# A change to a kernel

A Trainium2 kernel in raw Bass. Each change is traced through the code before it is run; then its result is given, and at the end why.

## The inputs

The reference program's inputs, by name, type and shape:

~~~text
x: float32 [1, 1024, 128]
cond_1024: float32 [1, 128]
ctx_1024: float32 [1, 6404, 128]
L0_xcond_q_mu: float32 [1, 1, 128]
L0_xcond_q_logsig: float32 [1, 1, 128]
L0_xcond_lnkv_g: float32 [128]
L0_xcond_lnkv_b: float32 [128]
L0_xcond_lnq_g: float32 [128]
L0_xcond_lnq_b: float32 [128]
L0_xcond_lnm_g: float32 [128]
L0_xcond_lnm_b: float32 [128]
L0_xcond_lnp_g: float32 [128]
L0_xcond_lnp_b: float32 [128]
L0_xcond_wk: float32 [128, 128]
L0_xcond_bk: float32 [128]
L0_xcond_wv: float32 [128, 128]
L0_xcond_bv: float32 [128]
L0_xcond_wq: float32 [128, 128]
L0_xcond_bq: float32 [128]
L0_xcond_wu: float32 [128, 128]
L0_xcond_bu: float32 [128]
L0_xcond_w1: float32 [128, 128]
L0_xcond_b1: float32 [128]
L0_xcond_w2: float32 [128, 128]
L0_xcond_b2: float32 [128]
L0_ffn_ln1_w: float32 [128]
L0_ffn_ln1_b: float32 [128]
L0_ffn_q_w: float32 [128, 128]
L0_ffn_q_b: float32 [128]
L0_ffn_k_w: float32 [128, 128]
L0_ffn_k_b: float32 [128]
L0_ffn_v_w: float32 [128, 128]
L0_ffn_v_b: float32 [128]
L0_ffn_o_w: float32 [128, 128]
L0_ffn_o_b: float32 [128]
L0_ffn_ln2_w: float32 [128]
L0_ffn_ln2_b: float32 [128]
L0_ffn_router_w: float32 [128, 16]
L0_ffn_fc1_w: float32 [16, 128, 512]
L0_ffn_fc1_b: float32 [16, 512]
L0_ffn_fc2_w: float32 [16, 512, 128]
L0_ffn_fc2_b: float32 [16, 128]
L1_xcond_ln1_w: float32 [128]
L1_xcond_ln1_b: float32 [128]
L1_xcond_ln2_w: float32 [128]
L1_xcond_ln2_b: float32 [128]
L1_xcond_Wq: float32 [1024, 128]
L1_xcond_Wkv: float32 [2048, 128]
L1_xcond_Wo: float32 [128, 1024]
L1_ffn_rW1: float32 [128, 256]
L1_ffn_rb1: float32 [256]
L1_ffn_rW2: float32 [256, 4]
L1_ffn_rb2: float32 [4]
L1_ffn_We1: float32 [4, 128, 512]
L1_ffn_be1: float32 [4, 512]
L1_ffn_We2: float32 [4, 512, 128]
L1_ffn_be2: float32 [4, 128]
~~~

## The kernel

This version passes the check below. Parts that the changes do not touch are left out, as marked.

~~~python
import concourse.bass as bass
from concourse import mybir
from contextlib import ExitStack
F32 = mybir.dt.float32
F32R = mybir.dt.float32r
BF16 = mybir.dt.bfloat16
U32 = mybir.dt.uint32
ALU = mybir.AluOpType
ACT = mybir.ActivationFunctionType
AX = mybir.AxisListType.X
ds = bass.ds
P = 128
D = 128
TOKENS = 1024
TT = TOKENS // P
CTX = 6404
# ... lines 17 to 26 left out
GROUP = 4
# ... lines 28 to 53 left out
class Signal:
    def __init__(self, sem):
        self.sem, self.total = sem, 0
    def at(self, n):
        return self.total + n
    def link(self, engine, instruction):
        self.total += 1
        instruction.then_inc(self.sem, 1)
        engine.wait_ge(self.sem, self.total)
# ... lines 63 to 118 left out
def norms_and_clears(k, once, twice, turned, queries_by_row, keys_by_row, values, zeros, mask, peaks):
    S = {name: k.sig("norms_" + name) for name in ("scaled", "rooted", "cleared", "normed", "turned", "kept", "hidden")}
    step = k.sig("norm_step")
    mean, variance, root = k.moments[:, 0:TT, 0], k.moments[:, 0:TT, 1], k.stat
    with k.nc.Block() as block:
        @block.vector
        def _(v):
# ... lines 126 to 131 left out
            v.tensor_scalar(root[:, 0, 0:TT], variance, 1.0 + EPS, EPS * EPS, ALU.mult, ALU.add).then_inc(S["scaled"].sem, 1)
            v.tensor_scalar(root[:, 1, 0:TT], variance, EPS, None, ALU.add).then_inc(S["scaled"].sem, 1)
# ... lines 134 to 161 left out
        def _(pool):
            pool.wait_ge(S["scaled"].sem, S["scaled"].at(1))
            pool.tensor_tensor(k.stat[:, 2, 0:TT], root[:, 0, 0:TT], k.half[:, 0:TT], ALU.pow).then_inc(S["rooted"].sem, 1)
            pool.memset(values[:], 0.0).then_inc(S["cleared"].sem, 1)
            pool.wait_ge(S["scaled"].sem, S["scaled"].at(2))
# ... lines 167 to 172 left out
def transpose_rows(k, src, dst, gain=None, shift=None):
    turned, kept = k.sig("turned"), k.sig("turned_kept")
    with k.nc.Block() as block:
# ... lines 176 to 188 left out
        def _(act):
            act.wait_ge(turned.sem, turned.at(TT))
            if gain is None:
                act.activation(dst[:, 512:1024], k.ps[:, 1, :], ACT.Copy).then_inc(kept.sem, 1)
# ... lines 193 to 214 left out
RING = 3
def slot_attention(k, A):
# ... lines 217 to 219 left out
    S = {name: k.sig("slot_" + name) for name in (
        "constants", "columns", "rows", "squares", "x", "varied", "rooted", "shifted", "normed", "turned", "kept", "keys", "high",
        "low", "scaled", "biases", "bias_kept", "transposed", "arranged", "combined", "combined_kept", "sigma", "x_varied",
        "x_rooted", "x_normed", "spread", "made", "q_varied", "q_rooted", "q_normed", "q_turned", "q_kept", "q_made", "q_high",
        "q_low", "scored", "largest", "bias", "expd", "copied", "inverted", "subbed", "weighed", "weighed_high",
        "valued", "added", "cleared", "counted", "summed", "vsum", "biased", "rows_biased", "updated", "rows_made", "m_varied", "m_rooted",
# ... lines 226 to 234 left out
    def wait(engine, name, n):
        if n > 0:
            engine.wait_ge(S[name].sem, n)
# ... lines 238 to 241 left out
    with ExitStack() as ctx:
        sb = lambda name, shape, dtype=F32: k.sb(name, shape, dtype, ctx=ctx)
        k_high = sb("k_high", [P, CTX], F32R)
        k_low = sb("k_low", [P, CTX], F32R)
# ... lines 246 to 250 left out
        update = sb("slots_update", [P, TOKENS])
        q_high = sb("q_high", [P, TOKENS], F32R)
        q_low = sb("q_low", [P, TOKENS], F32R)
        probs = sb("slot_probs", [P, RING, TOKENS])
# ... lines 255 to 282 left out
        with nc.Block() as block:
# ... lines 284 to 306 left out
            def _(pe):
# ... lines 308 to 314 left out
                def project(n):
                    wait(pe, "kept", n + 1)
                    wait(pe, "low", n - 1)
# ... lines 318 to 331 left out
                def transpose_values():
                    wait(pe, "scaled", 2)
# ... lines 334 to 346 left out
                def score(it, i):
# ... lines 348 to 352 left out
                    if it == 0 and i % PREP == 0:
                        wait(pe, "low", i // PREP + 1)
# ... lines 355 to 375 left out
                for n in range(PIECES):
# ... lines 377 to 384 left out
                    if n == 1:
                        wait(pe, "scaled", 1)
# ... lines 387 to 392 left out
                for h in range(2):
                    wait(pe, "low", PIECES)
# ... lines 395 to 429 left out
            def _(act):
# ... lines 431 to 454 left out
                def exponential(it, i):
# ... lines 456 to 461 left out
                    wait(act, "added", g - RING + 1)
# ... lines 463 to 479 left out
                for it in range(ITERATIONS):
# ... lines 481 to 484 left out
                    wait(act, "added", (it + 1) * N)
# ... lines 486 to 498 left out
            def _(v):
# ... lines 500 to 519 left out
                    done("low", v.scalar_tensor_tensor(out=k_low[:, at], in0=key_banks[n % 2][:, 0:width_of(n)], scalar=bias[:],
                                                       in1=k_high[:, at].bitcast(F32), op0=ALU.add, op1=ALU.subtract))
# ... lines 522 to 546 left out
                def bound(it, i):
# ... lines 548 to 550 left out
                    wait(v, "largest", g + 1)
                    done("bias", v.tensor_scalar(small[0:n, r, 1:2], small[0:n, r, 0:1], -SLOT_SCALE, None, ALU.mult))
                def subtract(it, i):
                    g, n, r = it * N + i, rows_of_tile(i), i % RING
                    wait(v, "copied", g + 1)
                    wait(v, "added", g - RING + 1)
# ... lines 557 to 562 left out
                        done("scaled", v.tensor_scalar(to[:], k.square(name), k.col("L0_xcond_lnkv_g"), None, ALU.mult))
# ... lines 564 to 608 left out
                for it in range(ITERATIONS):
# ... lines 610 to 616 left out
                    if it == 0:
                        wait(v, "summed", 1)
# ... lines 619 to 652 left out
            def _(pool):
# ... lines 654 to 659 left out
                def weigh(it, i):
                    g, n, r = it * N + i, rows_of_tile(i), i % RING
                    wait(pool, "inverted", g + 1)
                    wait(pool, "added", g - RING + 1)
# ... lines 664 to 721 left out
def causal_parts(k, xaT, spare, context, queries_by_row, keys_by_row, values, zeros, mask, peaks, sent):
    nc = k.nc
    S = {name: k.sig("parts_" + name) for name in ("laid", "projected", "whole", "high", "low", "zeroed")}
    scale = 0
    with nc.Block() as block:
# ... lines 727 to 752 left out
        def _(v):
            v.wait_ge(S["laid"].sem, S["laid"].at(3))
            for n, half in enumerate(halves):
# ... lines 756 to 760 left out
                v.tensor_tensor(values[:, half, :, 0:HD0], by_head(k.ps[:, half, 2 * D:3 * D]),
                                by_head(k.row("L0_ffn_v_b").unsqueeze(1).to_broadcast([P, 4, D])),
                                ALU.add).then_inc(S["low"].sem, 1)
                for m, (whole, rows, high, low) in enumerate(((context, queries_by_row, HIGH, MIXED),
                                                              (spare, keys_by_row, HIGH, OTHER))):
                    v.wait_ge(S["high"].sem, S["high"].at(2 * n + m + 1))
                    v.tensor_tensor(rows[:, half, :, low:low + HD0], by_head(whole[:, half, :]),
                                    rows[:, half, :, high:high + HD0].bitcast(F32),
                                    ALU.subtract).then_inc(S["low"].sem, 1)
            v.wait_ge(S["low"].sem, S["low"].at(6))
        @block.scalar
        def _(act):
            act.wait_ge(S["laid"].sem, S["laid"].at(3))
            for n, half in enumerate(halves):
                for m, (whole, rows, other) in enumerate(((context, queries_by_row, OTHER),
# ... lines 776 to 779 left out
                    act.activation(flat(rows[:, half, :, other:other + HD0]), source,
                                   ACT.Copy).then_inc(S["high"].sem, 1)
# ... lines 782 to 788 left out
    order = [("queries", 0), ("keys", 0)] + [("fill", 0) + f for f in fills] + [("shift", 0)]
# ... lines 790 to 810 left out
def causal_attention(k, hidden, xaT, spare, context, sent):
    nc = k.nc
    with ExitStack() as ctx:
# ... lines 814 to 819 left out
        probs = k.sb("causal_probs", [P, 3, GROUP, TOKENS], ctx=ctx)
# ... lines 821 to 825 left out
        peak = k.sb("causal_peaks", [P, TT, GROUP], ctx=ctx)
        norms_and_clears(k, hidden, spare, xaT, queries_by_row, keys_by_row, values, zeros, mask, peaks)
        causal_parts(k, xaT, spare, context, queries_by_row, keys_by_row, values, zeros, mask, peaks, sent)
        S = {name: k.sig("causal_" + name, True) for name in (
            "made", "taken_vector", "taken_scalar", "piece", "peaked", "negated", "selected", "added", "kept",
            "inverted")}
        ring = [k.ps[:, 2 * n:2 * n + 2, :] for n in range(SLOTS)]
        out = k.ps[:, 6:8, :]
        order = causal_order()
# ... lines 835 to 847 left out
        def wait(engine, name, n):
            if n > 0:
                engine.wait_ge(S[name].sem, S[name].at(n))
        def slot(unit):
            return ring[place[unit] % SLOTS]
        def wait_taken(engine, unit):
            wait(engine, *taken[unit])
        def wait_made(engine, unit):
            wait(engine, "made", place[unit] + 1)
        with nc.Block() as block:
            @block.tensor
            def _(pe):
# ... lines 860 to 869 left out
                def score(unit, g, j, a, b, pair):
                    for n in range(2):
                        h = slice(PART * (2 * pair + n), PART * (2 * pair + n) + USED)
                        last = pe.matmul(slot(unit)[:, n, 0:b - a], keys[g % 2][h, j * P:(j + 1) * P],
                                         queries[g % 2][h, j * P + a:j * P + b], start=True, stop=True)
                    last.then_inc(S["made"].sem, 1)
                def add(g, j):
# ... lines 877 to 880 left out
                    for bank in range(j // 4, 2):
                        a, b = max(j * P, bank * 512), bank * 512 + 512
                        for h in range(GROUP):
                            last = pe.matmul(out[PART * h:PART * h + PART, bank, a - bank * 512:512],
                                             values[:, j, g * GROUP + h, :], probs[:, j % 3, h, a - j * P:b - j * P],
                                             start=j == 0, stop=j == 4 * bank + 3)
                    last.then_inc(S["added"].sem, 1)
                for unit in order:
# ... lines 889 to 905 left out
                    elif kind == "shift":
                        wait(pe, "negated", g + 1)
# ... lines 908 to 916 left out
            def _(v):
                def fill(unit, g, t, a, b, pair):
# ... lines 919 to 921 left out
                    if whole:
                        last = v.reduce_max(peaks[:, t, heads(pair), a // 512], slot(unit)[:, :, 0:whole], axis=AX)
                    if diagonal:
# ... lines 925 to 927 left out
                        for n in range(2):
                            last = v.tensor_tensor_reduce(
                                out=masked[:, 2 * (turn % 4) + n, :], in0=slot(unit)[:, n, whole:whole + P], in1=mask[:], scale=1.0,
# ... lines 931 to 933 left out
                def negate(g):
                    wait(v, *taken[by_vector[[n for n, u in enumerate(by_vector) if u[:2] == ("fill", g)][-1]]])
                    v.reduce_max(peak[:], peaks[:], axis=AX).then_inc(S["peaked"].sem, 1)
                    wait(v, "peaked", g + 1)
                    v.tensor_scalar(queries_by_row[:, :, group_columns(g), ONE], peak[:], -1.0, None,
                                    ALU.mult).then_inc(S["negated"].sem, 1)
                def back(unit, g):
                    wait_made(v, unit)
                    rows = slot(unit).rearrange("p b (t h c) -> p (b t) h c", t=4, h=GROUP)
                    v.reciprocal(inverse[:], rows[:, :, :, HD0]).then_inc(S["inverted"].sem, 1)
                    wait(v, "inverted", g + 1)
# ... lines 945 to 957 left out
            def _(act):
                def keep(unit, tile):
                    wait_made(act, unit)
                    act.activation(tile[:].rearrange("p (b c) -> p b c", b=2), slot(unit),
                                   ACT.Copy).then_inc(S["taken_scalar"].sem, 1)
                def exponential(unit, g, j, a, b, pair):
                    wait_made(act, unit)
                    if a == 0 and pair == 0:
                        wait(act, "added", TT * g + j - 2)
                    act.activation(probs[:, j % 3, heads(pair), a:b], slot(unit)[:, :, 0:b - a], ACT.Exp,
                                   scale=float(HD0) ** -0.5).then_inc(S["taken_scalar"].sem, 1)
                for unit in order:
# ... lines 970 to 976 left out
                    elif kind == "keep":
                        wait(act, "added", TT * (g + 1))
                        act.activation(out_sb[:].rearrange("p (b c) -> p b c", b=2), out,
                                       ACT.Copy).then_inc(S["kept"].sem, 1)
            @block.gpsimd
            def _(pool):
                for g in range(NG):
                    for j in range(TT):
                        wait(pool, "taken_scalar", first_score[g, j])
                        diagonal = probs[:, j % 3, :, 0:P]
# ... lines 987 to 989 left out
def route(k, xt, xtT, router, weights, scatter, gather):
    nc = k.nc
    with ExitStack() as ctx:
# ... lines 993 to 997 left out
        probs = sb("router_probs", [P, TT, E0])
        total = sb("router_total", [P, TT, 1])
        chosen = sb("chosen", [P, TT, 2 * E0])
        before = sb("chosen_before", [P, TT + 1, 2 * E0])
# ... lines 1002 to 1004 left out
        slot = sb("slot", [P, TT, 2])
# ... lines 1006 to 1010 left out
        with nc.Block() as block:
# ... lines 1012 to 1029 left out
            def _(v):
# ... lines 1031 to 1036 left out
                keep(k, v, v.tensor_tensor(probs[:], logits[:], best[:, :, 0:1].to_broadcast([P, TT, E0]),
                                           ALU.subtract))
        made.total += 4
        ready.total += TT
        with nc.Block() as block:
            @block.scalar
            def _(act):
                act.activation(probs[:], probs[:], ACT.Exp).then_inc(exp_s.sem, 1)
            @block.vector
            def _(v):
# ... lines 1047 to 1056 left out
                keep(k, v, v.reduce_sum(total[:].squeeze(2), probs[:], axis=AX))
                keep(k, v, v.reciprocal(total[:], total[:]))
                keep(k, v, v.tensor_tensor(probs[:], probs[:], total[:].to_broadcast([P, TT, E0]), ALU.mult))
        exp_s.total += 1
        with nc.Block() as block:
# ... lines 1062 to 1068 left out
            def _(v):
# ... lines 1070 to 1078 left out
                keep(k, v, v.reduce_sum(slot[:], both(product), axis=AX))
                keep(k, v, v.reduce_sum(kept[:], both(chosen), axis=AX))
                for n in range(2):
                    keep(k, v, v.tensor_tensor(product[:, :, n * E0:(n + 1) * E0], probs[:],
# ... lines 1083 to 1089 left out
                keep(k, v, v.scalar_tensor_tensor(out=flat(slot), in0=flat(placef), scalar=float(CAP), in1=flat(slot),
                                                  op0=ALU.mult, op1=ALU.add))
                keep(k, v, v.tensor_tensor(slot[:], slot[:], kept[:], ALU.mult))
                keep(k, v, v.tensor_copy(gather[:], slot[:]))
                keep(k, v, v.tensor_scalar(kept[:], kept[:], -1.0, 1.0, ALU.mult, ALU.add))
                keep(k, v, v.tensor_tensor(spare[:], spare[:], kept[:], ALU.mult))
                keep(k, v, v.tensor_tensor(slot[:], slot[:], spare[:], ALU.add))
                keep(k, v, v.tensor_copy(scatter[:], slot[:]))
        ready.total += 1
def sixteen_experts(k, A, xt, hidden_rows, weights, scatter, gather, sent, back):
    nc = k.nc
    got = nc.dram_tensor("experts_out", [E0 * CAP, D], F32, kind="Internal").ap()
    RING = 4
    S = {name: k.sig("expert_" + name) for name in (
        "sent", "biases", "bias_scaled", "turned", "input", "up", "gelu", "down", "scaled", "stored", "combined", "summed")}
# ... lines 1105 to 1107 left out
    with ExitStack() as ctx:
# ... lines 1109 to 1119 left out
        with nc.Block() as block:
# ... lines 1121 to 1129 left out
            def _(v):
# ... lines 1131 to 1133 left out
                v.tensor_tensor(k.x[:], k.x[:], hidden_rows[:], ALU.add).then_inc(S["summed"].sem, 1)
                for part in (k.zT[:, 0:LAT0], k.zT[:, REST0:KEYS]):
                    v.tensor_scalar(part, part, k.col("L1_xcond_ln1_w"), k.col("L1_xcond_ln1_b"), ALU.mult,
                                    ALU.add).then_inc(S["summed"].sem, 1)
                v.wait_ge(S["summed"].sem, S["summed"].at(3))
# ... lines 1139 to 1146 left out
        def run(engine, step):
            for e in range(RING):
                step(engine, e, e % 2, e)
            with engine.Fori(1, E0 // RING) as m:
                for q in range(RING):
                    step(engine, m * RING + q, q % 2, q)
        def early(e):
            return isinstance(e, int) and e < 2
# ... lines 1155 to 1160 left out
        def keep_turned(copy, engine, banks):
            for b in banks:
                engine.wait_ge(S["turned"].sem, S["turned"].at(4 * b + 4))
                copy(inputs[:, 4 * b:4 * b + 4, :].rearrange("p e c -> p (e c)"), k.ps[:, b, :]) \
                    .then_inc(S["input"].sem, 1)
        def tensor_step(pe, e, r, q):
# ... lines 1167 to 1170 left out
            if not early(e):
# ... lines 1172 to 1178 left out
        def down(pe, e, r, q):
            pe.wait_ge(S["gelu"].sem, S["gelu"].at(1) + e)
            if not early(e):
                pe.wait_ge(S["scaled"].sem, S["scaled"].at(-1) + e)
# ... lines 1183 to 1186 left out
        def vector_step(v, e, r, q):
            v.wait_ge(S["down"].sem, S["down"].at(1) + e)
            one = lambda tile: tile[:, ds(e, 1), :].squeeze(1)
            v.scalar_tensor_tensor(out=one(result), in0=k.ps[:, 6 + r, 0:D], scalar=KEEP, in1=one(b2), op0=ALU.mult,
                                   op1=ALU.add).then_inc(S["scaled"].sem, 1)
        def scalar_step(act, e, r, q):
            act.wait_ge(S["up"].sem, S["up"].at(1) + e)
            if not early(e):
# ... lines 1195 to 1199 left out
        with nc.Block() as block:
# ... lines 1201 to 1226 left out
            def _(act):
                keep_turned(lambda to, bank: act.activation(to, bank, ACT.Copy), act, (2, 3))
                run(act, scalar_step)
            @block.gpsimd
            def _(pool):
                for m in range(E0 // RING):
                    a = m * RING
                    pool.wait_ge(S["scaled"].sem, S["scaled"].at(a + RING))
# ... lines 1235 to 1272 left out
def dense_experts(k, A, out):
    nc = k.nc
    S = {name: k.sig("dense_" + name, True) for name in (
        "router_loaded", "up_loaded", "down_loaded", "numbered", "varied", "rooted", "normed", "turned", "kept_scalar",
        "kept_vector", "router_up", "router_gelu", "router_down", "taken", "shifted", "expd", "up", "gelu", "down", "added",
# ... lines 1278 to 1280 left out
    def wait(engine, name, n):
        if n > 0:
            engine.wait_ge(S[name].sem, S[name].at(n))
    with ExitStack() as ctx:
# ... lines 1285 to 1298 left out
        probs = sb("dense_probs", [P, TT, E1])
# ... lines 1300 to 1303 left out
        with nc.Block() as block:
            @block.sync
            def _(sp):
# ... lines 1307 to 1312 left out
                for t in range(0, TT, 2):
                    wait(sp, "added", TT * (E1 - 1) + t + 2)
# ... lines 1315 to 1317 left out
            def _(pe):
# ... lines 1319 to 1328 left out
                def down(e):
# ... lines 1330 to 1333 left out
                    if e >= 2:
                        wait(pe, "added", TT * (e - 1))
# ... lines 1336 to 1369 left out
            def _(act):
                wait(act, "turned", 1)
                act.activation(y[:, columns[0]], k.ps[:, 6, :], ACT.Copy).then_inc(S["kept_scalar"].sem, 1)
# ... lines 1373 to 1376 left out
                for e in range(E1):
                    if e == 1:
                        wait(act, "router_down", 1)
                    if e == 2:
                        wait(act, "shifted", 1)
                        act.activation(probs[:], probs[:], ACT.Exp).then_inc(S["expd"].sem, 1)
# ... lines 1383 to 1389 left out
            def _(v):
# ... lines 1391 to 1399 left out
                for h in range(2):
                    wait(v, "rooted", h + 1)
                    for t in halves[h]:
                        last = v.tensor_scalar(normed[:, t, :], k.x[:, t, :], k.moments[:, t, 0:1], k.stat[:, 2, t:t + 1],
                                               ALU.subtract, ALU.mult)
# ... lines 1405 to 1417 left out
                v.tensor_tensor(probs[:], logits[:, :, 0:E1], best[:, :, 0:1].to_broadcast([P, TT, E1]),
                                ALU.subtract).then_inc(S["shifted"].sem, 1)
# ... lines 1420 to 1430 left out
                keep(k, v, v.reduce_sum(total[:].squeeze(2), probs[:], axis=AX))
                keep(k, v, v.reciprocal(total[:], total[:]))
                keep(k, v, v.tensor_tensor(probs[:], probs[:], total[:].to_broadcast([P, TT, E1]), ALU.mult))
                keep(k, v, v.tensor_tensor(probs[:], probs[:], chosen[:, 0], ALU.mult))
                for e in range(E1):
                    for t in range(TT):
                        last = v.scalar_tensor_tensor(out=k.x[:, t, :], in0=be2[:, e, :], scalar=probs[:, t, e:e + 1],
                                                      in1=k.x[:, t, :], op0=ALU.mult, op1=ALU.add)
                    keep(k, v, last)
                for e in range(E1):
                    for t in range(TT):
                        wait(v, "down", 2 * e + t // 4 + 1)
                        if e:
                            wait(v, "added", TT * (e - 1) + t + 1)
                        v.scalar_tensor_tensor(out=k.x[:, t, :],
                                               in0=k.ps[:, 4 + 2 * (e % 2) + t // 4, t % 4 * P:(t % 4 + 1) * P],
                                               scalar=probs[:, t, e:e + 1], in1=k.x[:, t, :], op0=ALU.mult,
                                               op1=ALU.add).then_inc(S["added"].sem, 1)
# ... lines 1449 to 1470 left out
TQ = TT // 2
HALF = TQ * P
BLOCK = 4 * P
# ... lines 1474 to 1487 left out
def perceiver_order():
    order = [("queries", 0), ("produce", 0, 0, None, None)]
# ... lines 1490 to 1496 left out
    order += [("peak", 0), ("shift", 0)]
    for h in range(HALVES):
        g, more = h // 2, h + 1 < HALVES
        ahead = [("fill", h + 1, b, t) for b in range(BLOCKS) for t in range(TQ)] if more else []
        for s in range(BLOCKS):
# ... lines 1502 to 1522 left out
            elif s == LAST:
                adds = [("add", h, i) for i in tiles_of(s - 1)]
                if more:
                    order.append(("peak", h + 1))
# ... lines 1527 to 1540 left out
            if s == CHUNKS + 2 and h:
                order.append(("output", h - 1))
        assert not ahead
    h = HALVES - 1
    order.append(("denominators", h))
    order += [("add", h, i) for i in tiles_of(LAST)]
    order.append(("evacuate", h))
    order += [("invert", h, n) for n in range(CHUNKS)] + [("scale", h), ("output", h)]
    return order
def perceiver_attention(k, A, rows):
# ... lines 1551 to 1557 stand in the diff
    place = {e: n for n, e in enumerate(entries)}
    number = {}
    for kind in ("queries", "scores", "shift", "denominators", "output", "add", "peak", "evacuate", "invert", "scale", "sum",
                 "pool"):
        number.update({e: n + 1 for n, e in enumerate([e for e in order if e[0] == kind])})
    highs = {e: n + 1 for n, e in enumerate([e for e in order if e[0] == "produce" and e[1] is not None])}
    made_values = {e: n + 1 for n, e in enumerate([e for e in order if e[0] == "produce" and e[3] is not None])}
    keys_of = {e[1:3]: n for e, n in highs.items()}
    values_of = {e[3:5]: n for e, n in made_values.items()}
    scored = {e[1:3]: number[e] for e in entries if e[0] == "scores"}
    fills = []
    for e in order:
        if e[0] == "fill":
            fills.append(e)
        elif e[0] == "scores" and e[3] is not None:
            fills.append(e[3])
    fill_number = {e: n for n, e in enumerate(fills)}
    first_fills = BLOCKS * TQ
    with ExitStack() as ctx:
        k_high = k.sb("pair_k_high", [P, RING1, BLOCK], F32R, ctx=ctx)
        k_low = k.sb("pair_k_low", [P, RING1, BLOCK], F32R, ctx=ctx)
# ... lines 1579 to 1583 left out
        probs = k.sb("pair_probs", [P, 2, 4, 2, HALF], ctx=ctx)
        total = k.sb("pair_total", [P, 2, HALF], ctx=ctx)
        pooled = k.sb("pair_total_pool", [P, 3, HALF], ctx=ctx)
# ... lines 1587 to 1589 left out
        peak = k.sb("pair_peak_columns", [P, P + TQ], ctx=ctx)
# ... lines 1591 to 1598 left out
        peak_columns = peak[:].rearrange("p (n c) -> p n c", c=TQ)[:, 0:HD1 // TQ + 1:HD1 // TQ, :]
        def wait(engine, name, n):
            if n > 0:
                engine.wait_ge(S[name].sem, S[name].at(n))
        def slot(e):
            return ring[place[e] % 2]
        def wait_made(engine, e):
            wait(engine, "made", place[e] + 1)
        def width(b):
            return min(BLOCK, KEYS - b * BLOCK)
        def ring_of(g, b):
            return (g * BLOCKS + b) % RING1
        def first_banks(f):
# ... lines 1612 to 1617 stand in the diff
            return probs[:, (h * BLOCKS + i // 4) % 2, i % 4]
        def two_steps_back(h, s):
            return (h, s - 2) if s >= 2 else (h - 1, s - 2 + BLOCKS)
        with nc.Block() as block:
            @block.vector
            def _(v):
                v.memset(one_rows[:].bitcast(F32), 0.0).then_inc(S["cleared"].sem, 1)
                v.memset(peak[:], 0.0).then_inc(S["cleared"].sem, 1)
                wait(v, "cleared", 2)
# ... lines 1627 to 1629 left out
        with nc.Block() as block:
            @block.sync
            def _(sp):
# ... lines 1633 to 1636 left out
                def load_last(g):
                    for n, head in enumerate(heads):
# ... lines 1639 to 1646 left out
                    load_last(g)
            @block.tensor
            def _(pe):
                LOADS = 4 * 16
                def wait_free(e):
                    n = place[e] - 2
                    if n < 0:
                        return
                    old = entries[n]
# ... lines 1656 to 1663 stand in the diff
                        wait(pe, "expd", number[old])
                    elif old[0] == "shift":
                        wait(pe, "shifted", number[old])
                    elif old[0] == "denominators":
                        wait(pe, "denominated", number[old])
                    elif old[0] == "output":
                        wait(pe, "joined", number[old])
                def queries(e, h):
                    wait_free(e)
                    wait(pe, ("weights_even", "weights_odd")[h // 2 % 2], LOADS * (h // 4 + 1))
                    pe.matmul(slot(e)[:, 0, :], wq[:, h // 2 % 2, :], latents[:, h % 2 * HALF:(h % 2 + 1) * HALF], start=True,
                              stop=True).then_inc(S["made"].sem, 1)
                def produce(e, kg, kb, vg, vb):
                    wait_free(e)
                    if kg is not None:
                        wait(pe, ("weights_even", "weights_odd")[kg % 2], LOADS * (kg // 2 + 1))
                        last = pe.matmul(slot(e)[:, 0, 0:width(kb)], wk[:, kg % 2, :],
                                         k.zT[:, kb * BLOCK:kb * BLOCK + width(kb)], start=True, stop=True)
                    if vg is not None:
                        wait(pe, ("weights_even", "weights_odd")[vg % 2], LOADS * (vg // 2 + 1))
                        for t in range(-(-width(vb) // P)):
                            a, n = vb * BLOCK + t * P, min(P, width(vb) - t * P)
                            last = pe.matmul(slot(e)[0:n, 1, t * P:(t + 1) * P], k.zT[:, a:a + n], wv[:, vg % 2, :],
                                             start=True, stop=True)
                    last.then_inc(S["made"].sem, 1)
                def fill(f, head):
                    h, b, t = f[1:]
                    if head == 0:
                        wait(pe, "qhigh", number["queries", h])
                        wait(pe, "high", keys_of[h // 2, b])
# ... lines 1694 to 1696 left out
                        bank = fill_bank(f, head)
                    else:
                        wait(pe, "peaked", 2 * fill_number[f] - 2)
                        bank = first_banks(f)[:, head, :]
                    pe.matmul(bank[:, 0:width(b)], q_high[h % 2][heads[head], t * P:(t + 1) * P],
                              k_high[heads[head], ring_of(h // 2, b), 0:width(b)], start=True,
                              stop=True).then_inc(S["filled"].sem, 1)
                def scores(e, h, i, f):
                    wait_free(e)
                    if i == 0:
# ... lines 1707 to 1713 stand in the diff
                        left = (one_rows[heads[head], 0:n], k_high[heads[head], r, columns],
                                k_low[heads[head], r, columns], k_high[heads[head], r, columns])[m]
                        right = (q_shift, q_high[h % 2], q_high[h % 2], q_low[h % 2])[m][heads[head], :]
                        return pe.matmul(slot(e)[0:n, head, :], left, right, start=m == 0, stop=m == 3)
                    turns = [(head, m) for m in range(4) for head in range(2)]
                    if f is not None:
                        turns = turns_of(PLACES[i % 4])
                    final = [turn for turn in turns if turn[0] != "fill"][-1]
                    for turn in turns:
                        if turn[0] == "fill":
# ... lines 1724 to 1728 left out
                def add(e, h, i):
# ... lines 1730 to 1733 left out
                    if i == 0:
                        wait(pe, "evacuated", h)
                        wait(pe, "peaked", 2 * first_fills)
                    for head in range(2):
                        last = pe.matmul(out[heads[head], :], values[0:n, ring_of(h // 2, i // 4), i % 4, heads[head]],
                                         probs_of(h, i)[0:n, head, :], start=i == 0, stop=i == TILES)
                    last.then_inc(S["added"].sem, 1)
                def shift(e, h):
                    wait_free(e)
                    wait(pe, "negated", number["peak", h])
                    for t in range(TQ):
                        last = pe.transpose(slot(e)[:, 0, t * P:(t + 1) * P], peak[:, t:t + P], k.ident[:])
                    last.then_inc(S["made"].sem, 1)
                def denominators(e, h):
                    wait_free(e)
                    wait(pe, "pooled", number["pool", h, LAST, "third"])
                    for head in range(2):
                        last = pe.matmul(slot(e)[heads[head], 0, :], k.ones[:, 0:HD1], pooled[:, 1 + head], start=True,
                                         stop=True)
                    last.then_inc(S["made"].sem, 1)
                def output(e, h):
                    wait_free(e)
                    wait(pe, "scaled", h + 1)
                    wait(pe, ("wo_even", "wo_odd")[h // 2 % 2], 2 * 16 * (h // 4 + 1))
                    for t in range(TQ):
                        last = pe.matmul(slot(e)[:, 0, t * P:(t + 1) * P], raw[:, t * P:(t + 1) * P], wo[:, h // 2 % 2, :],
# ... lines 1760 to 1772 left out
                        add(e, *e[1:])
                    elif e[0] == "shift":
                        shift(e, *e[1:])
                    elif e[0] == "denominators":
                        denominators(e, *e[1:])
                    elif e[0] == "output":
                        output(e, *e[1:])
            @block.scalar
            def _(act):
# ... lines 1782 to 1787 stand in the diff
                        if u == 0:
                            wait(act, "summed", number["sum", old, s, "first"])
                        elif u == 1:
                            if s < LAST:
                                wait(act, "summed", number["sum", old, s, "second"])
                            wait(act, "pooled", number["pool", old, s, "first"])
                        elif u == 2 and s < LAST:
                            wait(act, "pooled", number["pool", old, s, "first"])
                        elif u == 2:
                            wait(act, "summed", number["sum", old, s, "second"])
                        else:
                            wait(act, "pooled", number["pool", old, s, "second"])
                    act.activation(probs_of(h, i)[0:n], slot(e)[0:n], ACT.Exp, scale=1.0 / 8.0).then_inc(S["expd"].sem, 1)
                for e in order:
                    if e[0] == "queries":
                        wait_made(act, e)
                        act.activation(q_high[e[1] % 2][:], slot(e)[:, 0, :], ACT.Copy).then_inc(S["qhigh"].sem, 1)
                    elif e[0] == "produce":
                        kg, kb, vg, vb = e[1:]
                        wait_made(act, e)
# ... lines 1808 to 1813 stand in the diff
                            if width(vb) % P:
                                act.activation(to[0:REST, whole * P:(whole + 1) * P],
                                               slot(e)[0:REST, 1, whole * P:(whole + 1) * P], ACT.Copy)
                            act.activation(to[:, 0:whole * P], slot(e)[:, 1, 0:whole * P],
                                           ACT.Copy).then_inc(S["valued"].sem, 1)
                    elif e[0] == "scores":
                        exponential(e, *e[1:3])
                    elif e[0] == "shift":
                        wait_made(act, e)
                        act.activation(q_shift[:], slot(e)[:, 0, :], ACT.Copy).then_inc(S["shifted"].sem, 1)
                    elif e[0] == "denominators":
                        wait_made(act, e)
                        wait(act, "scaled", e[1])
                        act.activation(inverse[:], slot(e)[:, 0, :], ACT.Copy).then_inc(S["denominated"].sem, 1)
                    elif e[0] == "evacuate":
                        h = e[1]
                        wait(act, "added", number["add", h, TILES])
                        if h:
                            wait_made(act, ("output", h - 1))
                        act.activation(raw[:], out, ACT.Copy).then_inc(S["evacuated"].sem, 1)
            @block.vector
            def _(v):
                def read_fill(f):
                    h, b, t = f[1:]
                    if h == 0:
                        wait(v, "filled", 2 * fill_number[f] + 2)
                        v.reduce_max(peaks[:, :, t, b], first_banks(f)[:, :, 0:width(b)],
                                     axis=AX).then_inc(S["peaked"].sem, 2)
                        return
                    for head in range(2):
                        wait(v, "filled", 2 * fill_number[f] + head + 1)
                        if head == 0 and b == 0 and t == 0:
                            wait(v, "largest", h)
                        v.reduce_max(peaks[:, head, t, b:b + 1], fill_bank(f, head)[:, 0:width(b)],
                                     axis=AX).then_inc(S["peaked"].sem, 1)
                def add_sums(e, h, s, part):
# ... lines 1850 to 1852 left out
                    if s == 0 and part == "first":
                        if h:
                            wait(v, "pooled", number["pool", h - 1, LAST, "second"])
                        v.tensor_copy(total[:], probs_of(h, i)).then_inc(S["summed"].sem, 1)
                        return
                    wait(v, "summed", number[e] - 1)
                    both = slice(0, 1 if part == "second" and s < LAST else 2)
                    v.tensor_tensor(total[0:n, both], total[0:n, both], probs_of(h, i)[0:n, both],
                                    ALU.add).then_inc(S["summed"].sem, 1)
                for e in order:
                    if e[0] == "queries":
                        h = e[1]
                        wait(v, "qhigh", number[e])
                        v.tensor_tensor(q_low[h % 2][:], slot(e)[:, 0, :], q_high[h % 2][:].bitcast(F32),
# ... lines 1867 to 1873 stand in the diff
                                            k_high[:, r, 0:width(kb)].bitcast(F32), ALU.subtract).then_inc(S["low"].sem, 1)
                    elif e[0] == "fill":
                        read_fill(e)
                    elif e[0] == "scores":
                        if e[3] is not None:
                            read_fill(e[3])
                    elif e[0] == "peak":
                        h = e[1]
                        wait(v, "peaked", 2 * fill_number["fill", h, LAST, TQ - 1] + 2)
                        if h:
                            wait_made(v, ("shift", h - 1))
                        v.reduce_max(peak_columns, peaks[:], axis=AX).then_inc(S["largest"].sem, 1)
                        wait(v, "largest", h + 1)
                        v.tensor_scalar(peak_columns, peak_columns, -1.0, None, ALU.mult).then_inc(S["negated"].sem, 1)
                    elif e[0] == "sum":
                        add_sums(e, *e[1:])
                    elif e[0] == "invert":
                        h, n = e[1:]
                        wait(v, "denominated", h + 1)
                        part = inverse[:, n * P:(n + 1) * P]
                        v.reciprocal(part, part).then_inc(S["inverted"].sem, 1)
                    elif e[0] == "output":
                        h = e[1]
                        wait_made(v, e)
                        if h > 1:
                            wait(v, "joined", number[e] - 1)
                        some = rows[:, h % 2 * TQ:(h % 2 + 1) * TQ, :].rearrange("p t d -> p (t d)")
                        v.tensor_tensor(some, some, slot(e)[:, 0, :], ALU.add).then_inc(S["joined"].sem, 1)
                wait(v, "joined", HALVES)
            @block.gpsimd
            def _(pool):
                def add_sums(e, h, s, part):
                    n = number[e]
                    if s == LAST and part == "third":
                        wait(pool, "pooled", n - 1)
                        pool.tensor_tensor(pooled[:, 2], pooled[:, 2], pooled[:, 0], ALU.add).then_inc(S["pooled"].sem, 1)
                        return
                    if s == LAST and part == "second":
                        wait(pool, "summed", number["sum", h, LAST, "second"])
                        wait(pool, "pooled", n - 1)
                        pool.tensor_tensor(pooled[:, 1:3], pooled[:, 1:3], total[:], ALU.add).then_inc(S["pooled"].sem, 1)
                        return
                    wait(pool, "summed", number["sum", h, s, "second"])
                    if s == LAST:
                        wait(pool, "expd", scored[h, 4 * s + 1])
                        wait(pool, "pooled", n - 1)
                        pool.tensor_tensor(pooled[:, 1:3], pooled[:, 1:3], probs_of(h, 4 * s + 1),
                                           ALU.add).then_inc(S["pooled"].sem, 1)
                        return
                    if part == "second":
                        wait(pool, "expd", scored[h, 4 * s + 3])
                        wait(pool, "pooled", n - 1)
                        pool.tensor_tensor(pooled[:, 1:3], pooled[:, 1:3], probs_of(h, 4 * s + 3),
                                           ALU.add).then_inc(S["pooled"].sem, 1)
                        return
                    wait(pool, "expd", scored[h, 4 * s + 2])
                    three = probs[:, (h * BLOCKS + s) % 2].rearrange("p u h n -> p (u h) n")[:, 3:6]
                    if s == 0:
                        if h:
                            wait_made(pool, ("denominators", h - 1))
                        pool.tensor_copy(pooled[:], three).then_inc(S["pooled"].sem, 1)
# ... lines 1935 to 1940 stand in the diff
                    elif e[0] == "scale":
                        h = e[1]
                        wait(pool, "evacuated", h + 1)
                        wait(pool, "inverted", CHUNKS * (h + 1))
                        pool.tensor_tensor(raw[:], raw[:], inverse[:], ALU.mult).then_inc(S["scaled"].sem, 1)
def build(nc, A, out, stages=(1, 2, 3, 4)):
    with ExitStack() as ctx:
        k = Core(nc, ctx)
        k.cols = k.sb("column_parameters", [P, sum(COL_N)])
        k.ident = k.sb("identity", [P, P])
# ... lines 1951 to 1969 left out
def kernel(**inputs):
# ... lines 1971 to 1973 left out
    a = {name: np.asarray(value) for name, value in inputs.items()}
# ... lines 1975 to 2000 left out
    for name, value in laid.items():
# ... lines 2002 to 2009 left out
~~~

## The check

Each version is built for the chip and then run in the instruction-level simulator with its race detector on. The run must end, and the outputs must be finite and agree with the reference within bounds. A version can fail by a data race, a semaphore race, a deadlock, NaN or inf, wrong values, a read of memory that it has not written, or a refusal by the build. The simulator fills memory that was never written with NaN and refuses most reads of bytes that still belong to an earlier tile.

## Change 1, to the kernel above

~~~diff
--- before.py
+++ after.py
@@ -1551,7 +1551,7 @@
     nc = k.nc
     S = {name: k.sig("pair_" + name, True) for name in (
         "cleared", "weights_even", "weights_odd", "wo_even", "wo_odd", "made", "expd", "high", "low", "valued", "qhigh", "qlow", "shifted", "filled", "peaked",
-        "largest", "negated", "added", "summed", "pooled", "denominated", "inverted", "evacuated", "scaled", "joined")}
+        "largest", "raw_keys", "first_low", "negated", "added", "summed", "pooled", "denominated", "inverted", "evacuated", "scaled", "joined")}
     order = perceiver_order()
     ringed = ("queries", "produce", "scores", "shift", "denominators", "output")
     entries = [e for e in order if e[0] in ringed]
@@ -1612,6 +1612,17 @@
             return k.ps[:, 6 - 2 * (fill_number[f] % 2):8 - 2 * (fill_number[f] % 2), :]
         def fill_bank(f, head):
             return k.ps[:, 5 + (2 * fill_number[f] + head) % 3, :]
+        def early(e):
+            return order.index(e) < order.index(("peak", 0))
+        first_keys = {e: n + 1 for n, e in enumerate([e for e in highs if early(e)])}
+        def raw_key(e):
+            return probs[:, 0, (first_keys[e] - 1) % 4, 0]
+        def wait_low(engine, g, b):
+            n = keys_of[g, b]
+            if n <= len(first_keys):
+                wait(engine, "first_low", n)
+            else:
+                wait(engine, "low", n - len(first_keys))
         def parts_of(i):
             return P if i < TILES else REST
         def probs_of(h, i):
@@ -1656,8 +1667,10 @@
                     if old[0] == "queries":
                         wait(pe, "qlow", number[old])
                     elif old[0] == "produce":
-                        if old in highs:
-                            wait(pe, "low", highs[old])
+                        if old in first_keys:
+                            wait(pe, "raw_keys", first_keys[old])
+                        elif old in highs:
+                            wait(pe, "low", highs[old] - len(first_keys))
                         if old in made_values:
                             wait(pe, "valued", made_values[old])
                     elif old[0] == "scores":
@@ -1707,7 +1720,7 @@
                         wait(pe, "qlow", number["queries", h])
                         wait(pe, "shifted", number["shift", h])
                     if i % 4 == 0:
-                        wait(pe, "low", keys_of[h // 2, i // 4])
+                        wait_low(pe, h // 2, i // 4)
                     n = parts_of(i)
                     r, columns = ring_of(h // 2, i // 4), slice(i % 4 * P, i % 4 * P + n)
                     def product(head, m):
@@ -1782,6 +1795,8 @@
                 def exponential(e, h, i):
                     n, u = parts_of(i), i % 4
                     wait_made(act, e)
+                    if h == 0 and i == 0:
+                        wait(act, "first_low", len(first_keys))
                     old, s = two_steps_back(h, i // 4)
                     if old >= 0 and 4 * s + u <= TILES:
                         wait(act, "added", number["add", old, 4 * s + u])
@@ -1808,6 +1823,10 @@
                         if kg is not None:
                             act.activation(k_high[:, ring_of(kg, kb), 0:width(kb)], slot(e)[:, 0, 0:width(kb)],
                                            ACT.Copy).then_inc(S["high"].sem, 1)
+                            if e in first_keys:
+                                wait(act, "first_low", first_keys[e] - 4)
+                                act.activation(raw_key(e)[:, 0:width(kb)], slot(e)[:, 0, 0:width(kb)],
+                                               ACT.Copy).then_inc(S["raw_keys"].sem, 1)
                         if vg is not None:
                             whole = width(vb) // P
                             to = values[:, ring_of(vg, vb)].rearrange("p t d -> p (t d)")
@@ -1867,7 +1886,7 @@
                                         ALU.subtract).then_inc(S["qlow"].sem, 1)
                     elif e[0] == "produce":
                         kg, kb = e[1:3]
-                        if kg is not None:
+                        if kg is not None and e not in first_keys:
                             wait(v, "high", highs[e])
                             r = ring_of(kg, kb)
                             v.tensor_tensor(k_low[:, r, 0:width(kb)], slot(e)[:, 0, 0:width(kb)],
@@ -1935,6 +1954,12 @@
                     else:
                         wait(pool, "pooled", n - 1)
                         pool.tensor_tensor(pooled[:], pooled[:], three, ALU.add).then_inc(S["pooled"].sem, 1)
+                for e, n in first_keys.items():
+                    kg, kb = e[1:3]
+                    r = ring_of(kg, kb)
+                    wait(pool, "raw_keys", n)
+                    pool.tensor_tensor(k_low[:, r, 0:width(kb)], raw_key(e)[:, 0:width(kb)],
+                                       k_high[:, r, 0:width(kb)].bitcast(F32), ALU.subtract).then_inc(S["first_low"].sem, 1)
                 for e in order:
                     if e[0] == "pool":
                         add_sums(e, *e[1:])
~~~

### Trace

1. Hunks in order.
- Signals: adds "raw_keys" and "first_low".
- Helpers: `early`, `first_keys` (key-producing entries before `("peak", 0)`, numbered 1..F), `raw_key(e)` = `probs[:, 0, (n-1) % 4, 0]`, `wait_low`.
- `wait_free`: an early produce slot is freed by "raw_keys"; later ones by "low" with F subtracted.
- `scores`: the "low" wait becomes `wait_low`.
- `exponential`: at h=0, i=0 ScalarE waits "first_low" ≥ F.
- ScalarE produce: a second Copy of PSUM bank `slot(e)[:, 0]` into `raw_key(e)`, after "first_low" ≥ n−4, incrementing "raw_keys".
- VectorE produce: skips entries of `first_keys`.
- GpSimd: F subtractions `k_low = raw_key − k_high`, ahead of its `order` loop, incrementing "first_low".

2. Shapes. TT = 8, TQ = 4, HALF = 512, BLOCK = 512. `probs` is [P, 2, 4, 2, 512] fp32, so `raw_key(e)` is [P, 512], and `width(kb)` ≤ 512 fits. The four staging rows are `probs[:,0,0,0]` to `probs[:,0,3,0]`. No SBUF is added.

3. Counting. `highs` is built in the order of `order`, so the early entries are a prefix and `first_keys[e] == highs[e]` for n ≤ F. VectorE now increments "low" only for entries F+1 onward, so entry m raises it to m−F, which matches `highs[old] - len(first_keys)` and `wait_low`. The value of F comes from lines 1490 to 1496, which are left out; the head-0 fills before `("peak", 0)` wait `keys_of[0, b]` for every b, so F is about BLOCKS. Lines 1694 to 1696 and 1730 to 1733 are left out, and no printed wait on "low" remains unadjusted.

4. Staging ring. ScalarE copy n writes row (n−1) % 4. n=1..4: the wait value is ≤ 0 and is skipped, rows 0..3 are fresh. n=5 writes row 0 after "first_low" ≥ 1, the subtraction that read row 0. n=9 waits ≥ 5, again row 0's last reader. n=F waits F−4. Each overwrite follows the completion of its reader. GpSimd reads row (n−1) % 4 after `wait(pool, "raw_keys", n)`, which the writing Copy itself increments.

5. Does GpSimd see `k_high` written? It reads `k_high[:, r, 0:width(kb)]` with only the "raw_keys" wait; no wait on "high" appears. The `k_high` Copy is the ScalarE instruction directly before the staging Copy. The Trainium skill, "PSUM — Partial Sum Buffer", states that the ScalarE queue is strict FIFO and that an increment attached to an engine instruction fires on its completion. The kernel leans on this for ScalarE in the same branch: the `to[0:REST, ...]` Copy has no increment and is covered by the later Copy's "valued". That precedent does not settle it alone, since strict FIFO is stated of the queue, and the warning about same-engine read-after-write concerns a following instruction on the same engine, not a consumer behind a later instruction's semaphore. Here the reader is another engine behind the completion of the later Copy, in a queue that does not reorder. The order holds on that statement; this is the thinnest point.

6. Freeing the PSUM slot. Readers of an early slot are now all on ScalarE: the `k_high` Copy, the staging Copy (bank 0), and the values Copies (bank 1). `wait_free` for the ringed entry two places after early entry n waits "raw_keys" ≥ n, plus "valued" where values exist. The staging Copy is the last reader of bank 0, and VectorE no longer touches that bank, so no two-engine bank conflict arises from the change.

7. Waits that leave with the VectorE block: `wait(v, "high", highs[e])` for early entries. What VectorE does next is `read_fill`, behind "filled", and `fill` holds `wait(pe, "high", keys_of[h // 2, b])` on TensorE. `k_high` readers keep their order.

8. Staging rows against the real use of `probs`. The first write of `probs[:, 0]` by an exponential is h=0, i=0, `probs_of(0,0)` = `probs[:, 0, 0]`, now behind "first_low" ≥ F. i=1..3 write rows 1..3 later in ScalarE's stream, after that wait has passed. All staging Copies precede `("peak", 0)` in `order`, and the scores follow `("shift", 0)`, so "first_low" ≥ F implies every staging write and read is complete. Leftover staged keys in partitions that a short tile does not rewrite: i=0..3 have `parts_of(i) = P` and overwrite both heads in full, so nothing stale survives.

9. Readers of `k_low`. `scores` at i % 4 == 0 calls `wait_low(pe, h // 2, i // 4)`. For g=0, b=0: n=1, "first_low" ≥ 1. For the last early block: "first_low" ≥ F. For n=F+1: "low" ≥ 1. For h=1 the same waits are already met. A later VectorE write into the same ring place of `k_low` follows "high", hence "made" of a later produce on TensorE, which stands after the score matmuls that read that place, which waited on "first_low". GpSimd's read of `k_high[r]` is the same instruction, so the later ScalarE overwrite of `k_high[r]` is behind that chain too. The passing code needs all early blocks in the ring until the scores, so no early entry shares r with another.

10. Deadlock? Trip n: produce n on TensorE waits "raw_keys" ≥ n−1 when the old entry is an early produce; ScalarE copy n needs "made" and "first_low" ≥ n−4; GpSimd n needs "raw_keys" ≥ n. Each wait points to a smaller index or to an earlier stage of the same index. GpSimd has no earlier work in this block that depends on scores, since the loop stands before `for e in order`. The exponential's wait for F needs copies 1..F, all earlier in ScalarE's stream. No cycle forms.

11. Semaphores. "raw_keys" has one incrementing engine (ScalarE), "first_low" one (GpSimd), and "low" still only VectorE, so each wait value names one instruction. How many semaphores `k.sig` can hand out is left out; two more against 256 per core is small.

12. Legality. GpSimd operands are `k_low`, `probs` and `k_high`, all SBUF, which respects its lack of PSUM access; that is the purpose of the staging. The output `k_low` is F32R. Whether GpSimd may write float32r, the Trainium skill does not say; the printed code shows VectorE and ScalarE writing that type, and GpSimd only fp32 tiles. This stays an open risk of a build refusal or of different rounding. Consecutive GpSimd subtractions touch disjoint ring places and rows, on all 128 partitions, with no cross-core read. The staged value is an fp32 copy of PSUM, so the subtraction receives the same numbers as before.

13. Weighing. No printed line shows a certain fault. The riskiest new access is GpSimd's read of `k_high`, closed by `wait(pool, "raw_keys", n)` through ScalarE's FIFO order; the reuse of `probs` is closed by `wait(act, "first_low", len(first_keys))`. Possible but unshown are a refusal of the F32R output on GpSimd and an unadjusted wait in left-out lines. The forecast is a pass.

Verdict before the run: it passes the check (chance of passing: 77 in 100).

### Result

The version passed the check. It also gave the right result on a Trainium2 chip.

## Why change 1 passed

A near version failed with a data race:

~~~text
RaceCondition: Single-core race (core 0)
WRITE(pair_probs_100) without proper synchronization with prior op READ(pair_probs_100) which is Pool instruction #658, but this WRITE is only synchronized with Pool instructions through #656.
Prior Instruction I-39905 :  PL TensorTensor wait:S[slot_bias]>=166 out=[dt.float32r@pair_k_low_92_set+6144:[[8192, 128], [1, 512]]] in=[dt.float32@pair_probs_100_set:[[8192, 128], [1, 512]], dt.float32@pair_k_high_91_set+6144:[[8192, 128], [1, 512]]] op=AluOpType.subtract  update:S[slot_largest]++1
[cut]
~~~

From that version to this one:

~~~diff
--- before.py
+++ after.py
@@ -1796,4 +1796,6 @@
                     n, u = parts_of(i), i % 4
                     wait_made(act, e)
+                    if h == 0 and i == 0:
+                        wait(act, "first_low", len(first_keys))
                     old, s = two_steps_back(h, i // 4)
                     if old >= 0 and 4 * s + u <= TILES:
~~~

The change borrows four rows of `probs` as staging: `raw_key(e)` is `probs[:, 0, (first_keys[e] - 1) % 4, 0]`, written by ScalarE and read by GpSimd's subtraction into `k_low`. The first exponential (h=0, i=0) writes `probs_of(0, 0)` = `probs[:, 0, 0]`, which contains staging row 0, and i=1 to 3 cover rows 1 to 3.

The rule comes from the code and the message: a write over borrowed bytes must wait for their last reader. Before that exponential TensorE waits only `wait_low(pe, 0, 0)`, "first_low" ≥ 1, and ScalarE's staging waits stop four short, at `first_keys[e] - 4`. The line `wait(act, "first_low", len(first_keys))` covers the last four subtractions.

The near version lacks that line. Its message names I-39905, a Pool subtract reading `pair_probs_100` with no offset (row 0) into `pair_k_low_92`, as Pool #658, against a write synchronized only through #656. The writer is cut from the message. The printed writers of `probs` are the staging Copies and the exponentials; the Copies all stand before the added wait in ScalarE's stream, and the first exponential to write row 0 is h=0, i=0. Without the wait exponentials could replace staged keys and corrupt `k_low` (no chip run of that version is shown). The kernel before the change needed no such wait, since VectorE read the keys from PSUM.

The trace in hindsight. Step 8 decided it by naming the "first_low" ≥ F wait, the line the near version lacks; step 4 closed the staging ring. Step 13 ranked the `k_high` read as riskiest, while the demonstrated hazard was the reuse of `probs`. The result settles step 5 (the race detector accepted the order through "raw_keys") and step 12 (the build took GpSimd's F32R output, and the chip result was right). Step 3 guessed F from left-out lines and could not see the left-out waits. Step 9's claim that no early entries share r rested on the unprinted `RING1` and on what the passing code needs. Step 11's semaphore supply was also unprinted.

To carry over. When a change borrows an existing buffer as a staging ring, check that the first write of the buffer's normal use waits for the full count of the ring's readers. The ring's own reuse wait (n minus the depth) leaves the last readers uncovered.
